# A change to a kernel

A Trainium2 kernel in raw Bass. Each change is traced through the code before it is run; then its result is given, and at the end why.

## The inputs

From the reference program:

~~~python
kernel_name = 'mk_conv_seq_d2_conv_nchw512_80eca2'
~~~

The reference program's inputs, by name, type and shape:

~~~text
x: float32 [8, 512, 32, 32]
L0_conv_Wq: float32 [512, 512]
L0_conv_bq: float32 [512]
L0_conv_Wk: float32 [512, 512]
L0_conv_bk: float32 [512]
L0_conv_Wv: float32 [512, 512]
L0_conv_bv: float32 [512]
L0_conv_Wo: float32 [512, 512]
L0_conv_bo: float32 [512]
L0_conv_gamma: float32 [512]
L0_conv_beta: float32 [512]
L1_conv_gamma: float32 [512]
L1_conv_beta: float32 [512]
L1_conv_w_qkv: float32 [1536, 512]
L1_conv_b_qkv: float32 [1536]
L1_conv_w_proj: float32 [512, 512]
L1_conv_b_proj: float32 [512]
~~~

## The kernel

This version passes the check below. Parts that the changes do not touch are left out, as marked.

~~~python
from contextlib import ExitStack
import numpy as np
import concourse.bass as bass
from concourse import mybir
F32 = mybir.dt.float32
F32R = mybir.dt.float32r
ALU = mybir.AluOpType
ACT = mybir.ActivationFunctionType
AX_X = mybir.AxisListType.X
B, C, N = 8, 512, 1024
P = 128
HEADS = 8
D = C // HEADS
CT = C // P
NT = N // P
HALF = 512
NH = N // HALF
GROUPS = 32
GC = C // GROUPS
EPS = 1e-5
XT_SLOTS = 4
SLOTS = 3
GRAN = 16
HI, LO = 0, 1
THREE = ((HI, HI), (HI, LO), (LO, HI))
class Arena:
    def __init__(self, tensor, size):
        self.tensor, self.size, self.at = tensor, size, 0
    def take(self, *shape):
        n = int(np.prod(shape))
        assert self.at + n <= self.size, (self.at, n, self.size)
        view = self.tensor[:, self.at:self.at + n]
        self.at += n
        if len(shape) > 1:
            names = "abcdef"[:len(shape)]
            view = view.rearrange(f"p ({' '.join(names)}) -> p {' '.join(names)}",
                                  **dict(zip(names[1:], shape[1:])))
        return view
def f(ap):
    return ap.bitcast(F32)
def build(nc, x, wq_t, wv_t, wk, wo_t, bq0, bv0, bk0, bo0, gamma0, beta0, gamma1, beta1, w1, bqkv1, bproj1, out):
    y_dram = nc.dram_tensor("y_dram", [B, C, N], F32).ap()
    xn_dram = nc.dram_tensor("xn_dram", [B, P, 2, CT, N], F32R).ap()
    w1_dram = nc.dram_tensor("w1_dram", [GRAN, P, 2, CT, P], F32R).ap()
    x_v = x.rearrange("b (j p) n -> b p j n", p=P)
    y_v = y_dram.rearrange("b (j p) n -> b p j n", p=P)
    out_v = out.rearrange("b (j p) n -> b p j n", p=P)
    def rows(w):
        return w.rearrange("(j p) m -> p j m", p=P)
    def column(v):
        return v.rearrange("(j p) -> p j", p=P)
    with ExitStack() as ctx:
        def sb(name, shape, dt):
            return ctx.enter_context(nc.sbuf_tensor(name, shape, dt))
        def sem(name):
            return ctx.enter_context(nc.semaphore(name))
        R_SIZE, A_SIZE = 265 * 128, 64 * 256
# ... lines 58 to 87 left out
        probs = a1.take(SLOTS, 2, N)
        res32 = probs[:, 0:2].rearrange("p a h n -> p (a h) n")
        res_end = f(xn[:, 0])
        hi_slot = probs[:, SLOTS - 1].bitcast(F32R)
        y_row = a1.take(N)
# ... lines 93 to 99 left out
        SMALL = 680
# ... lines 101 to 128 left out
        psum = [ctx.enter_context(nc.psum_tensor(f"psum{i}", [P, 2, HALF], F32)) for i in range(4)]
        def bank(i):
            return psum[i // 2][:, i % 2, :]
# ... lines 132 to 173 left out
        y_loaded = [sem("y_loaded0"), sem("y_loaded12"), sem("y_loaded3")]
        k_full = [sem("k_full0"), sem("k_full1")]
        k_free = [sem("k_free0"), sem("k_free1")]
        q_full = [sem("q_full0"), sem("q_full1")]
        q_free = [sem("q_free0"), sem("q_free1")]
        k_copied = sem("k_copied")
        k_step = sem("k_step")
        v_first_full, v_first_done = sem("v_first_full"), sem("v_first_done")
        sums_full, sums_copied = sem("sums_full"), sem("sums_copied")
        sums_inverted = sem("sums_inverted")
        quarters_inverted = sem("quarters_inverted")
        recip_spread = sem("recip_spread")
        turn_full, turn_read = sem("turn_full"), sem("turn_read")
        next_norm_ready = sem("next_norm_ready")
        xn_made = sem("xn_made")
        xn_hi_done = sem("xn_hi_done")
        xn_lo_done = sem("xn_lo_done")
        xn_split = sem("xn_split")
        xn_stored = [sem("xn_stored0"), sem("xn_stored1")]
        xn_loaded = sem("xn_loaded")
        work_full = sem("work_full")
        work_free = sem("work_free")
        qk_hi_done = sem("qk_hi_done")
        max_ready = sem("max_ready")
        max_reduced = sem("max_reduced")
        scores_full = sem("scores_full")
        probs_ready = sem("probs_ready")
        pv_done = sem("pv_done")
        sum_step = sem("sum_step")
        last_sums = sem("last_sums")
        end_added = sem("end_added")
        o_ready = sem("o_ready")
        o_normed = sem("o_normed")
        hid_hi_done = sem("hid_hi_done")
        hid_lo_done = sem("hid_lo_done")
        res_loaded = sem("res_loaded")
        res_scaled = sem("res_scaled")
        out_stored = [sem("out_stored0"), sem("out_stored1")]
        block = ctx.enter_context(nc.Block())
        def wide(v):
            return v.unsqueeze(2).to_broadcast([P, CT, B])
        def group(i):
            return bank(6 + i)[:, 0:CT * B].rearrange("p (j b) -> p j b", b=B)
        gn_root = root_tmp.rearrange("p (j b) -> p j b", b=B)
        T0, U0, A0, RING0 = NT, NT + CT, NT + 2 * CT, NT + 3 * CT
        G_S, T_S, U_S, A_S, SPLITS = NT, NT + CT, NT + 2 * CT, NT + 3 * CT, NT + 4 * CT
        G0 = [min(g, CT - 2) * P for g in range(CT)]
        AHEAD = 3
        U_STEPS = 5
        def ring_bank(t):
            return bank(4 + t % 4)
        def k_bank(half):
            return psum[2 * half][:, 1 - half]
        def max_copy(k):
            return mx[:, k % NH * HALF:(k % NH + 1) * HALF]
        def q_bank(half):
            return psum[3 - half][:, half]
        PAIRS = CT
        QK, MAXES = 2 * NH, NT * NH
        COPIED = tuple(range(3, MAXES - 2, 2))
        Q_OF, K_OF = 0, 1
        QK_ORDER = ((K_OF, 0), (K_OF, 1), (Q_OF, 0), (Q_OF, 1))
        K_STEPS, K_COPIES = 2, 3
        WORK0 = 2 * MAXES
        NEXT = 2 * MAXES
        WORK = PAIRS * NEXT + NT + CT * NH
        assert WORK % 2 == 0 and WORK0 % 2 == 0
        def qk_used(b, p):
            return (b * PAIRS + p + 2) * QK
        def proj_used(b, t, last):
            before = (PAIRS - 1) * NEXT if last else PAIRS * NEXT + NT
            return b * WORK + (WORK0 + before + t)
        FIRST_MADE = NH * CT
        STORED = CT // 2 * 2 * 16
        ONE = 1
        ADDS = 2 * (NT - 1) - 1
        QUARTER = D // 2
        SPREAD = 2 * NH * 2 * 16
        def spreads(b, p):
            return b * PAIRS + p
        NORMED0 = HID0 = ONE + NH
        def slot_row(i):
            return i - SLOTS if i >= SLOTS else NT - SLOTS + (i - NT) % SLOTS
        def proj_tiles(last):
            if last:
                return [(o, half) for half in range(NH) for o in range(CT)]
            return [(o, half) for o in range(CT) for half in range(NH)]
        def end_bank(t):
            i = t % 6
            return (psum[3], psum[0], psum[2])[i // 2][:, i % 2]
        SCALE = 1.0 / float(np.sqrt(D))
        LAST_SUMS = ONE + (B * PAIRS - 1) * ADDS
        class Tally:
            def __init__(self):
                self.base, self.n, self.started = 0, 0, False
            def start(self, b):
                self.base, self.n, self.started = b * WORK, WORK0, True
            def next(self):
                self.n += 1
                return self.base + self.n, bank(6 + self.n % 2)
            def next_pair(self):
                self.n += 2
                return self.base + self.n
            def pair(self, m):
                return self.base + self.n + 2 * (m + 1)
            def skip(self, pairs):
                self.n += 2 * pairs
            def upto(self, n=0):
                return self.base + self.n - n
        def mirror(part, i):
            n = CT - 1 - i
            of = bank(part)[:, 0:n * P].rearrange("p (g c) -> p g c", c=P)
            return gs[:, part, i + 1:CT, i * P:(i + 1) * P], of
        @block.sync
        def _(sp):
# ... lines 289 to 304 left out
            def store_y(b):
                for h in range(NH):
                    sp.wait_ge(y_ready, b * NH * CT + (h + 1) * CT)
                    sp.dma_start(y_v[b, :, :, h * HALF:(h + 1) * HALF], y32[:, h]).then_inc(y_stored[h], 16)
            def x_free(b):
                sp.wait_ge(x_lo_done, (b + 1) * CT)
                sp.wait_ge(ring_full, b * RING0 + NT)
# ... lines 312 to 318 left out
            for h in range(NH):
                sp.wait_ge(y_stored[h], 16 * (B - 1))
            sp.dma_start(y_first, y_v[0]).then_inc(y_first_loaded, 16)
            sp.wait_ge(m_full, B * CT)
            sp.wait_ge(gran_stored, GRAN * 16)
            def pieces(first, n):
                return f(w1_dram[first:first + n].rearrange("g p a j m -> p g (a j m)"))
            def load_stream(slot, first):
                sp.dma_start(f(w_s[:, slot].rearrange("p g a j m -> p g (a j m)")), pieces(first, 2)).then_inc(ws_loaded[slot], 16)
            def load_y(tb, first=False):
                if not first:
                    sp.wait_ge(xn_stored[1], (tb - 1) * STORED)
                sp.dma_start(y_row, y_v[tb, :, 0]).then_inc(y_loaded[0], 16)
            load_stream(1, 0)
            sp.dma_start(f(w_v1.rearrange("p g a j m -> p g (a j m)")), pieces(3 * CT, CT)).then_inc(wv1_loaded, 16)
            load_stream(0, 2)
            store_y(B - 1)
            for h in range(NH):
                sp.wait_ge(y_stored[h], 16 * B)
            for half in out_stored:
                sp.sem_inc(half, ONE)
            sp.sem_inc(recip_spread, ONE)
            def spread(b, p, rows=range(2)):
                sp.wait_ge(quarters_inverted, (spreads(b, p) + 1) * CT)
                sp.wait_ge(o_normed, NORMED0 + (b * PAIRS + p) * NH)
                for k in range(2 * NH):
                    for r in rows:
                        at = k // NH * D + r * QUARTER
                        sp.dma_start(recip[at:at + QUARTER, k % NH], sums4[k * QUARTER:(k + 1) * QUARTER]).then_inc(recip_spread, 16)
            load_y(1, True)
            sp.wait_ge(qk_hi_done, QK)
            load_stream(1, 4)
            def batch1(b, last, stage):
                sp.wait_ge(qk_hi_done, qk_used(b, 0))
                load_stream(0, 6)
                sp.wait_ge(qk_hi_done, qk_used(b, 1))
                load_stream(1, 10 if last else 0)
                if stage:
                    load_y(b + 2)
                spread(b, 0)
                sp.wait_ge(qk_hi_done, qk_used(b, 2))
                load_stream(0, 8)
                if last:
                    sp.dma_start(res_end, y_v[b]).then_inc(res_loaded, 16)
                else:
                    for half in xn_stored:
                        sp.wait_ge(half, (b + 1) * STORED)
                    sp.dma_start(f(xn), f(xn_dram[b + 1])).then_inc(xn_loaded, 16)
                spread(b, 1)
                if not last:
                    sp.wait_ge(qk_hi_done, qk_used(b, 3))
                    load_stream(1, 10)
                spread(b, 2)
                if last:
                    for t, (o, half) in enumerate(proj_tiles(last)):
                        cols = slice(half * HALF, (half + 1) * HALF)
                        sp.wait_ge(work_free, proj_used(b, t + 1, last))
                        sp.dma_start(out_v[b, :, o, cols], res32[:, o, cols]).then_inc(out_stored[o // 2], 16)
                else:
                    sp.wait_ge(sums_full, ONE + (b + 1) * PAIRS)
                    sp.dma_start(res32, y_v[b]).then_inc(res_loaded, 16)
                    spread(b, PAIRS - 1, (1,))
                    for o in range(CT):
                        sp.wait_ge(work_free, proj_used(b, proj_tiles(last).index((o, NH - 1)) + 1, last))
                        sp.dma_start(out_v[b, :, o], res32[:, o]).then_inc(out_stored[o // 2], 16)
                        if o % 2:
                            load_stream(o // 2, 2 + o // 2 * 2)
            with sp.Fori(0, B - 2) as b:
                batch1(b, False, True)
            batch1(B - 2, False, False)
            batch1(B - 1, True, False)
            for half in out_stored:
                sp.wait_ge(half, ONE + (B + 1) * CT // 2 * 16)
        @block.gpsimd
        def _(pool):
            pool.memset(eye_wide, 0.0).then_inc(pool_step, 1)
            pool.memset(eye, 0.0).then_inc(pool_step, 1)
            pool.memset(mask[:, :], 0.0).then_inc(pool_step, 1)
            pool.memset(group_avg, 1.0 / GC).then_inc(pool_step, 1)
            pool.memset(ones64, 1.0).then_inc(pool_step, 1)
            pool.memset(f(ms), 0.0).then_inc(pool_step, 1)
            pool.memset(f(u3), 0.0).then_inc(pool_step, 1)
            pool.wait_ge(pool_step, 7)
            mid = eye_wide[:, C - P:C]
            pool.affine_select(out=mid, in_=mid, compare_op=ALU.not_equal, fill=1.0, base=0,
                               pattern=[[-1, P]], channel_multiplier=1).then_inc(pool_step, 1)
            pool.wait_ge(pool_step, 8)
            pool.affine_select(out=eye, in_=eye, compare_op=ALU.not_equal, fill=1.0, base=0,
                               pattern=[[-1, P]], channel_multiplier=1).then_inc(pool_step, 1)
            for h in range(2):
                pool.wait_ge(pool_step, 9 + h)
                pool.affine_select(out=mask[D * h:D * h + 32, :], in_=mask[D * h:D * h + 32, :],
                                   compare_op=ALU.not_equal, fill=-1.0, base=0,
                                   pattern=[[-1, NT]], channel_multiplier=1).then_inc(pool_step, 1)
            blocks = group_avg.rearrange("p (g c) -> p g c", c=GC)
            pool.wait_ge(pool_step, 11)
            pool.affine_select(out=blocks, in_=blocks, compare_op=ALU.is_ge, fill=0.0, base=0,
                               pattern=[[-GC, P // GC], [0, GC]], channel_multiplier=1).then_inc(pool_step, 1)
# ... lines 417 to 433 left out
            def split_rows(tb):
                pool.dma_start(p_sum, y_v[tb, :, 1:3]).then_inc(y_loaded[1], 16)
                for j in range(CT):
                    pool.wait_ge(xn_hi_done, FIRST_MADE + (tb - 1) * CT + j + 1)
                    pool.tensor_tensor(raw[j].bitcast(F32R), raw[j], f(hi_slot[:, j % 2]), ALU.subtract).then_inc(xn_split, 1)
                    pool.wait_ge(xn_split, (tb - 1) * CT + j + 1)
                    pool.dma_start(f(xn_dram[tb, :, HI, j]), f(hi_slot[:, j % 2])).then_inc(xn_stored[j % 2], 16)
                    pool.dma_start(f(xn_dram[tb, :, LO, j]), raw[j]).then_inc(xn_stored[j % 2], 16)
                    if j == 0:
                        pool.wait_ge(xn_stored[0], (tb - 1) * STORED + STORED // 2)
                        pool.dma_start(y_row, y_v[tb, :, 3]).then_inc(y_loaded[2], 16)
            pool.wait_ge(norm_ready, 1)
            split_rows(1)
            def batch1(b, last, stage):
                for half in xn_stored:
                    pool.wait_ge(half, (b if last else b + 1) * STORED)
                for p in range(PAIRS):
                    last_pair = last and p == PAIRS - 1
                    pairs = b * PAIRS + p
                    for i in range(1, NT):
                        for half in range(1 if last_pair or i == NT - 1 else NH):
                            cols = slice(half * HALF, (half + 1) * HALF)
                            if i == 1 and half == 0 and not last_pair:
                                pool.wait_ge(sums_full, ONE + pairs)
                            pool.wait_ge(probs_ready, ONE + pairs * 2 * NT + 2 * i + half + 1)
# ... lines 459 to 465 left out
            with pool.Fori(0, B - 2) as b:
                batch1(b, False, True)
            batch1(B - 2, False, False)
            batch1(B - 1, True, False)
        @block.scalar
        def _(act):
            def hi(to, of):
                act.activation(to, of, ACT.Copy).then_inc(hi_done, 1)
            def w_hi(w):
                act.wait_ge(w_loaded[w % 2], 16 * (w // 2 + 1))
                act.activation((w_v, w_q, w_o, w_k)[w][:, HI], w32[:, w % 2], ACT.Copy).then_inc(w_hi_done, 1)
            def xt_hi(b, n, first=False):
                act.wait_ge(ring_full, b * RING0 + n + 1)
                if not first or n >= XT_SLOTS:
                    act.wait_ge(xt_used, b * NT + n - XT_SLOTS + 1)
                hi(xt[:, n % XT_SLOTS, HI], ring_bank(n))
            def batch(b, first, last):
                for n in range(0 if first else AHEAD, NT):
                    xt_hi(b, n, first)
                    if 3 <= n < 3 + CT:
                        if n == 3:
                            for h in range(NH):
                                act.wait_ge(x_loaded[h], b * 16 + 16)
                            if not first:
                                act.wait_ge(y_full, b * NH * CT)
                        act.activation(xs[:, HI, n - 3], x32[:, n - 3], ACT.Copy).then_inc(x_hi_done, 1)
# ... lines 492 to 520 left out
                for h in range(NH):
                    act.wait_ge(y_stored[h], b * 16)
                    act.wait_ge(y_counted, b * NH * CT)
                    for o in range(CT):
                        act.wait_ge(y_full, b * NH * CT + h * CT + o + 1)
                        act.activation(y32[:, h, o], bank(o), ACT.Identity, bias=c_vec[:, o:o + 1]).then_inc(y_ready, 1)
                    if h == 0 and not last:
                        for n in range(AHEAD):
                            xt_hi(b + 1, n)
            batch(0, True, False)
            with act.Fori(1, B - 1) as b:
                batch(b, False, False)
            batch(B - 1, False, True)
            work = Tally()
            def norm_first(u):
                j, half = u % CT, u // CT
                cols = slice(half * HALF, (half + 1) * HALF)
                act.activation(xn[:, HI, j, cols], y_first[:, j, cols], ACT.Identity, scale=xn_scale[:, j, 0:1],
                               bias=xn_bias[:, j, 0:1]).then_inc(xn_hi_done, 1)
            def norm_row(tb, j, scale, bias):
                made = FIRST_MADE + (tb - 1) * CT + j + 1
                act.wait_ge(y_loaded[(0, 1, 1, 2)[j]], tb * 16)
                act.activation(raw[j], raw[j], ACT.Identity, scale=scale, bias=bias).then_inc(xn_made, 1)
                act.wait_ge(xn_made, made)
                if j >= 2:
                    act.wait_ge(xn_stored[j % 2], (tb - 1) * STORED + STORED // 2)
                act.activation(hi_slot[:, j % 2], raw[j], ACT.Copy).then_inc(xn_hi_done, 1)
            def q_hi(pair, par, i, made):
                half = QK_ORDER[i][1]
                act.wait_ge(q_full[half], made + 1)
                act.activation(q_hl[:, par, HI, half * HALF:(half + 1) * HALF], q_bank(half), ACT.Identity,
                               bias=bqkv_c[:, pair:pair + 1]).then_inc(qk_hi_done, 1)
            def k_copies(pair, i, made):
                half = QK_ORDER[i][1]
                ps = k_bank(half)
                act.wait_ge(k_full[half], made + 1)
                act.activation(k_hi[half], ps, ACT.Identity,
                               bias=bqkv_c[:, CT + pair:CT + pair + 1]).then_inc(qk_hi_done, 1)
                if half == 0:
                    if not isinstance(made, int):
                        act.wait_ge(k_free[1], made)
                    act.activation(k_raw[:, 0:P], ps[:, 0:P], ACT.Identity, scale=0.0, bias=nbk_c[:, pair:pair + 1])
                else:
                    act.wait_ge(k_free[0], made + 1)
                    act.wait_ge(k_copied, made * K_COPIES + 1)
                    act.activation(k_raw[:, 0:P], k_raw[:, HALF:HALF + P], ACT.Copy).then_inc(k_copied, 1)
                    act.wait_ge(k_copied, made * K_COPIES + 2)
                act.activation(k_raw[:, P:P + HALF], ps, ACT.Copy).then_inc(k_copied, 1)
            def qk_hi(pair, par, i, made):
                if QK_ORDER[i][0] == K_OF:
                    k_copies(pair, i, made)
                else:
                    q_hi(pair, par, i, made)
            def copy_sums(b, p, of):
                pairs = b * PAIRS + p
                act.wait_ge(sums_full, ONE + pairs + 1)
                act.wait_ge(recip_spread, ONE + spreads(b, p) * SPREAD)
                act.activation(sums4, of, ACT.Copy).then_inc(sums_copied, 1)
            def spread_last(b):
                p = PAIRS - 1
                act.wait_ge(quarters_inverted, (spreads(b, p) + 1) * CT)
                act.wait_ge(o_normed, NORMED0 + (b * PAIRS + p) * NH)
                for k in range(2 * NH):
                    at = k // NH * D
                    act.dma_start(recip[at:at + QUARTER, k % NH], sums4[k * QUARTER:(k + 1) * QUARTER]).then_inc(recip_spread, 16)
            def scale_res(b, o, res):
                if o == 0:
                    act.wait_ge(res_loaded, (b + 1) * 16)
                act.activation(res32[:, o], res[:, o], ACT.Identity, scale=bn_scale[:, o:o + 1],
                               bias=res_bias[:, o:o + 1]).then_inc(res_scaled, 1)
            def copy_max(pairs, m):
                k = COPIED.index(m)
                act.wait_ge(work_full, work.pair(m))
                act.wait_ge(max_reduced, NH + pairs * len(COPIED) + k - 1)
                act.activation(max_copy(k), psum[3][:, 1], ACT.Copy).then_inc(work_free, 1)
            def hid_hi(b, pair, h):
                cols = slice(h * HALF, (h + 1) * HALF)
                act.wait_ge(o_normed, NORMED0 + b * PAIRS * NH + pair * NH + h + 1)
                act.activation(hid[:, HI, pair, cols], o32s[:, pair % 2, cols], ACT.Identity,
                               bias=bqkv_c[:, 2 * CT + pair:2 * CT + pair + 1]).then_inc(hid_hi_done, 1)
            act.wait_ge(stats_ready, CT * (B + 1))
            act.activation(bn_scale, bn_mv[:, :, 1], ACT.Sqrt, bias=eps_c).then_inc(root_ready, 1)
            act.wait_ge(gn_averaged, 2)
            act.activation(gn_root, group(1), ACT.Sqrt, bias=eps_c).then_inc(root_ready, 1)
            act.activation(unused, eye[:, 0:CT], ACT.Exp)
            act.sem_inc(probs_ready, ONE)
            act.sem_inc(o_ready, ONE)
            act.sem_inc(sums_copied, ONE)
            act.wait_ge(norm_ready, 1)
            act.wait_ge(y_first_loaded, 16)
            for u in range(FIRST_MADE):
                norm_first(u)
            for i in range(QK):
                qk_hi(0, 0, i, 0)
            for i in range(NT):
                act.wait_ge(v_first_full, i + 1)
                act.activation(v_t[:, i], bank(i % CT), ACT.Copy).then_inc(v_first_done, 1)
                if i % 2:
                    norm_row(1, i // 2, xn_scale[:, i // 2, 1:2], xn_bias[:, i // 2, 1:2])
            def batch1(b, last, stage):
                work.start(b)
                for p in range(PAIRS):
                    more = p < PAIRS - 1 or not last
                    par, pairs = (p + 1) % 2, b * PAIRS + p
                    for i in range(QK):
# ... lines 626 to 630 left out
                    for i in range(NT):
# ... lines 632 to 660 left out
                                    act.wait_ge((sum_step, last_sums)[half], (LAST_SUMS, 0)[half] + max(before, 1))
                            act.activation(probs[:, i % SLOTS, :, cols], psum[half][:, :, :], ACT.Exp,
                                           scale=SCALE).then_inc(probs_ready, 1)
                        if p and more and i == 0:
                            copy_sums(b, p - 1, psum[2][:, 0])
                        if not more:
                            if i == 0:
                                for h in range(NH):
                                    hid_hi(b, p - 2, h)
                            if i == 2:
                                copy_sums(b, p - 1, psum[3][:, 0])
                            if i == NT - 1:
                                for h in range(NH):
                                    hid_hi(b, p - 1, h)
                    if more:
                        work.skip(MAXES)
                    act.wait_ge(hid_lo_done, ONE + pairs * NH)
                    act.wait_ge(pv_done, ONE + (pairs + 1) * NT)
                    act.activation(o32s[:, p % 2], psum[2][:, :, :].rearrange("p a n -> p (a n)"), ACT.Copy).then_inc(o_ready, 1)
                if not last:
                    for h in range(NH):
                        if h == 1:
                            copy_sums(b, PAIRS - 1, psum[1][:, 0])
                        hid_hi(b, PAIRS - 2, h)
                def norm_rows(js):
                    for j in js:
                        norm_row(b + 2, j, next_norm[:, 0, j:j + 1], next_norm[:, 1, j:j + 1])
                if stage:
                    act.wait_ge(sum_step, ONE + (b * PAIRS + PAIRS - 1) * ADDS + 2 * (2 * SLOTS - 1))
                    act.wait_ge(next_norm_ready, 2 * b + 2)
                    norm_rows(range(1))
                if last:
                    act.wait_ge(sum_step, LAST_SUMS + NT - 1)
                    act.wait_ge(last_sums, NT - 1)
                    for o in range(CT):
                        scale_res(b, o, res_end)
                else:
                    spread_last(b)
                for h in range(NH):
                    hid_hi(b, PAIRS - 1, h)
                if not last:
                    for o in range(CT):
                        scale_res(b, o, res32)
                if stage:
                    norm_rows(range(1, CT))
            with nc.Fori(0, B - 2, engines=[act.engine], hint_back_edge=True) as b:
                batch1(b, False, True)
            batch1(B - 2, False, False)
            batch1(B - 1, True, False)
        @block.vector
        def _(dve):
            def split_w(w):
                to = (w_v, w_q, w_o, w_k)[w]
                dve.wait_ge(w_hi_done, w + 1)
                dve.tensor_tensor(to[:, LO], w32[:, w % 2], f(to[:, HI]), ALU.subtract).then_inc(w_lo_done, 1)
            def split_last(js):
                dve.wait_ge(w_hi_done, 4)
                for j in js:
                    dve.tensor_tensor(w_k[:, LO, j], w32[:, 1, j], f(w_k[:, HI, j]), ALU.subtract).then_inc(w_lo_done, 1)
            dve.wait_ge(consts_ready, 1)
            FIRST, STEPS = 4, 1
            def lo(to, of, hi_part):
                dve.tensor_tensor(to, of, f(hi_part), ALU.subtract).then_inc(lo_done, 1)
            def xt_lo(b, n):
                dve.wait_ge(hi_done, b * SPLITS + n + 1)
                to = xt[:, n % XT_SLOTS]
                lo(to[:, LO], ring_bank(n), to[:, HI])
            steps = FIRST + B * STEPS
            def then(ins):
                nonlocal steps
                steps += 1
                ins.then_inc(dve_step, 1)
                dve.wait_ge(dve_step, steps)
            def channel_stats(j):
                dve.wait_ge(y_counted, B * NH * CT - CT + j + 1)
                dve.bn_aggr(bn_mv[:, j], stats[:, j].rearrange("p a k -> p (a k)")).then_inc(stats_ready, 1)
                dve.bn_aggr(mean_var[:, j, B - 1], stats[:, j, (B - 1) * NH:B * NH].rearrange("p a k -> p (a k)")).then_inc(stats_ready, 1)
                dve.wait_ge(stats_ready, CT * (B - 1) + 2 * (j + 1))
                then(dve.tensor_scalar(centred[:, j], mean_var[:, j, :, 0], bn_mv[:, j, 0:1], None, ALU.subtract))
            def batch_stats(b):
                for j in range(CT):
                    dve.bn_aggr(mean_var[:, j, b], stats[:, j, b * NH:(b + 1) * NH].rearrange("p a k -> p (a k)")).then_inc(stats_ready, 1)
            def batch(b, first, last):
# ... lines 744 to 778 left out
                def t_lo(o):
                    dve.wait_ge(hi_done, b * SPLITS + T_S + o + 1)
                    lo(ts[:, LO, o], stage32[:, o % 2], ts[:, HI, o])
                for o in range(CT):
                    dve.wait_ge(ring_full, b * RING0 + T0 + o + 1)
                    if not first or o >= 2:
                        dve.wait_ge(lo_done, b * SPLITS + (T_S + o - 1 if o >= 2 else 0))
                    dve.scalar_tensor_tensor(out=stage32[:, o % 2], in0=bias_rows[:, 1], scalar=s_col[:, o:o + 1],
# ... lines 787 to 819 left out
                def a_lo(g):
                    dve.wait_ge(hi_done, b * SPLITS + A_S + g + 1)
                    lo(a_s[:, LO, g], stage32[:, g % 2], a_s[:, HI, g])
# ... lines 823 to 840 left out
                for h in range(NH):
                    for o in range(CT):
                        dve.wait_ge(y_ready, b * NH * CT + h * CT + o + 1)
                        if first or last:
                            to = stats[:, o, b * NH + h, :]
                        else:
                            to = stats[:, o, bass.ds(b * NH + h, 1), :].rearrange("p a k -> p (a k)")
                        dve.bn_stats(to, y32[:, h, o]).then_inc(y_counted, 1)
                        if last and h == 1:
# ... lines 850 to 853 left out
                            else:
                                channel_stats(o - 1)
                    if h == 0 and not last:
                        for n in range(AHEAD):
                            xt_lo(b + 1, n)
            batch(0, True, False)
            with dve.Fori(1, B - 1) as b:
                batch(b, False, False)
            batch(B - 1, False, True)
            def inverse_root(root, v, tmp):
                then(dve.reciprocal(root, root))
                then(dve.tensor_tensor(tmp, root, root, ALU.mult))
                then(dve.scalar_tensor_tensor(out=tmp, in0=v, scalar=EPS, in1=tmp, op0=ALU.add, op1=ALU.mult))
                then(dve.tensor_scalar(tmp, tmp, -0.5, 1.5, ALU.mult, ALU.add))
                then(dve.tensor_tensor(root, root, tmp, ALU.mult))
# ... lines 869 to 895 left out
            def q_lo(pair, par, i, made):
                half = QK_ORDER[i][1]
                cols = slice(half * HALF, (half + 1) * HALF)
                dve.wait_ge(qk_hi_done, made * QK + i + 1)
                dve.scalar_tensor_tensor(out=q_hl[:, par, LO, cols], in0=q_bank(half), scalar=bqkv_c[:, pair:pair + 1],
                                         in1=f(q_hl[:, par, HI, cols]), op0=ALU.add,
                                         op1=ALU.subtract).then_inc(q_free[half], 1)
            def k_steps(par, i, made):
                half = QK_ORDER[i][1]
                ps, old = k_bank(half), k_raw[:, 0:HALF]
                cols = slice(half * HALF, (half + 1) * HALF)
                hi, lo = k_hl[:, par, HI, cols], k_hl[:, par, LO, cols]
                count = (made * NH + half) * K_STEPS
                dve.wait_ge(k_copied, made * K_COPIES + 1 + 2 * half)
                dve.tensor_tensor(hi, ps, old, ALU.subtract).then_inc(k_step, 1)
                dve.wait_ge(k_step, count + 1)
                dve.tensor_tensor(old, old, f(hi), ALU.add).then_inc(k_step, 1)
                dve.wait_ge(k_step, count + 2)
                dve.tensor_tensor(lo, ps, old, ALU.subtract).then_inc(k_free[half], 1)
            def qk_lo(pair, par, i, made):
                if QK_ORDER[i][0] == K_OF:
                    k_steps(par, i, made)
                else:
                    q_lo(pair, par, i, made)
            def max_tile(m, of=psum[3]):
                half, tile = m // NT, m % NT
                dve.wait_ge(work_full, work.pair(m))
                dve.reduce_max(max2[:, :, tile, half], of[:, :, :], AX_X).then_inc(work_free, 2)
            def first_head_max(m):
                half, tile = m // NT, m % NT
                dve.wait_ge(work_full, work.pair(m))
                dve.reduce_max(max2[:, 0, tile, half:half + 1], psum[3][:, 0], AX_X).then_inc(work_free, 1)
            def copied_max(m):
                half, tile = m // NT, m % NT
                dve.wait_ge(work_free, work.pair(m))
                dve.reduce_max(max2[:, 1, tile, half:half + 1], f(max_copy(COPIED.index(m))), AX_X).then_inc(max_reduced, 1)
            def max_join(copied):
                work.skip(MAXES)
                dve.wait_ge(work_free, work.upto())
                dve.wait_ge(max_reduced, copied)
                dve.reduce_max(max_cols[:, :, 0:NT], max2, AX_X).then_inc(max_ready, 1)
            def max_rows(pairs):
                dve.wait_ge(turn_full, pairs + 1)
                dve.wait_ge(scores_full, pairs * 2 * NT)
                dve.tensor_tensor(mx.rearrange("p (j t) -> p j t", j=NT), psum[0][:, 0, 0:P].unsqueeze(1).to_broadcast([P, NT, P]),
                                  mask[:, :].unsqueeze(2).to_broadcast([P, NT, P]), ALU.mult).then_inc(turn_read, 1)
            def v_tile(b, i):
                n, ps = work.next()
                dve.wait_ge(work_full, n)
                if i == 0:
                    dve.wait_ge(pv_done, ONE + b * PAIRS * NT)
                dve.tensor_copy(v_t[:, i], ps).then_inc(work_free, 1)
            def invert_sums(b, p, first, n):
                pairs = b * PAIRS + p
                if first == 0:
                    dve.wait_ge(sums_copied, ONE + pairs + 1)
                for piece in range(first, first + n):
                    part = sums4[:, piece * P:(piece + 1) * P]
                    dve.reciprocal(part, part).then_inc(quarters_inverted, 1)
            def invert_last(h):
                pairs = (B - 1) * PAIRS + PAIRS - 1
                if h == 0:
                    dve.wait_ge(sums_full, ONE + pairs + 1)
                    dve.wait_ge(o_normed, NORMED0 + pairs * NH)
                dve.reciprocal(recip[:, h], psum[1][:, h]).then_inc(sums_inverted, 1)
            def normalise(b, p, h, end=False):
                pairs = b * PAIRS + p
                cols = slice(h * HALF, (h + 1) * HALF)
                if h == 0:
                    dve.wait_ge(o_ready, ONE + pairs + 1)
                if end:
                    dve.wait_ge(sums_inverted, h + 1)
                elif h == 0:
                    dve.wait_ge(recip_spread, ONE + (spreads(b, p) + 1) * SPREAD)
                o32 = o32s[:, p % 2, cols]
                dve.tensor_tensor(o32, o32, recip[:, h], ALU.mult).then_inc(o_normed, 1)
            def add_last(i, pairs):
                if i == 1:
                    dve.wait_ge(sums_full, ONE + pairs)
                dve.wait_ge(probs_ready, ONE + pairs * 2 * NT + 2 * i + 2)
                if i > 1:
                    dve.wait_ge(last_sums, i - 1)
                cols = slice(HALF, N)
                dve.tensor_tensor(p_sum[:, :, cols], probs[:, 0, :, cols] if i == 1 else p_sum[:, :, cols],
                                  probs[:, i % SLOTS, :, cols], ALU.add).then_inc(last_sums, 1)
            def end_add(pairs):
                cols = slice(HALF, N)
                dve.wait_ge(probs_ready, ONE + (pairs + 1) * 2 * NT)
                dve.wait_ge(sum_step, ONE + pairs * ADDS + ADDS - 1)
                dve.tensor_tensor(p_sum[:, :, cols], p_sum[:, :, cols], probs[:, (NT - 1) % SLOTS, :, cols],
                                  ALU.add).then_inc(end_added, 1)
            def hid_lo(b, pair, h):
                cols = slice(h * HALF, (h + 1) * HALF)
                dve.wait_ge(hid_hi_done, b * PAIRS * NH + pair * NH + h + 1)
                dve.scalar_tensor_tensor(out=hid[:, LO, pair, cols], in0=o32s[:, pair % 2, cols],
                                         scalar=bqkv_c[:, 2 * CT + pair:2 * CT + pair + 1],
                                         in1=f(hid[:, HI, pair, cols]), op0=ALU.add, op1=ALU.subtract).then_inc(hid_lo_done, 1)
# ... lines 993 to 1017 left out
            def batch1(b, last, stage):
                work.start(b)
                for p in range(PAIRS):
                    more = p < PAIRS - 1 or not last
                    par, pairs = (p + 1) % 2, b * PAIRS + p
                    def next_qk(i):
                        if more:
                            qk_lo((p + 1) % PAIRS, par, i, pairs + 1)
                    max_rows(pairs)
                    next_qk(0)
                    if p >= 2:
                        for h in range(NH):
                            normalise(b, p - 2, h)
                    if not more:
                        end_add(pairs - 1)
                    next_qk(1)
# ... lines 1034 to 1041 left out
                    if more:
# ... lines 1043 to 1054 left out
                        max_join(NH + (pairs + 1) * len(COPIED))
                        if p < PAIRS - 2 or not last:
                            end_add(pairs)
                    else:
# ... lines 1059 to 1067 left out
                if last:
                    for h in range(NH):
                        invert_last(h)
                        normalise(b, PAIRS - 1, h, True)
                        hid_lo(b, PAIRS - 1, h)
                else:
# ... lines 1074 to 1088 left out
                for t, (o, half) in enumerate(proj_tiles(last)):
# ... lines 1090 to 1094 left out
                    dve.wait_ge(res_scaled, b * CT + o + 1)
                    dve.tensor_tensor(res32[:, o, cols], ps, res32[:, o, cols], ALU.add).then_inc(work_free, 1)
            with nc.Fori(0, B - 2, engines=[dve.engine], hint_back_edge=True) as b:
                batch1(b, False, True)
            batch1(B - 2, False, False)
            batch1(B - 1, True, False)
        @block.tensor
        def _(pe):
            def product(to, pairs):
                for i, (w, m) in enumerate(pairs):
                    last = pe.matmul(to, w, m, start=(i == 0), stop=(i == len(pairs) - 1))
                return last
            def transpose_x(b, n, first=False):
                if n % (NT // NH) == 0:
                    pe.wait_ge(x_loaded[n // (NT // NH)], b * 16 + 16)
                if n >= 4 or not first:
                    pe.wait_ge(lo_done, b * SPLITS + n - 3)
                for j in range(CT):
                    last = pe.transpose(ring_bank(n)[:, j * P:(j + 1) * P], x32[:, j, n * P:(n + 1) * P], eye)
                last.then_inc(ring_full, 1)
            def four_tiles(to, split0, bank_free, stationary, moving, done, weights=0):
                def step(o, j):
                    for i, (w, m) in enumerate(THREE):
                        last = pe.matmul(to(o), stationary(w, j, o), moving(m, j), start=(j == 0 and i == 0),
                                         stop=(j == CT - 1 and i == 2))
                    return last
# ... lines 1121 to 1132 left out
            def batch(b, first, last_batch):
                def gram(n):
                    pe.wait_ge(lo_done, b * SPLITS + n + 1)
                    for g in range(CT):
                        if n == 0 and not first:
                            pe.wait_ge(y_ready, b * NH * CT - CT + g + 1)
                        for i, (w, m) in enumerate(THREE):
# ... lines 1140 to 1157 left out
                def transpose_g(part, i):
                    to = mirror(part, i)[1]
                    for k in range(i + 1, CT):
                        last = pe.transpose(to[:, k - i - 1], f(gs[:, part, i, k * P:(k + 1) * P]), eye)
                    return last
                def t_product(o, j):
                    for i, (w, m) in enumerate(THREE):
                        last = pe.matmul(ring_bank(T0 + o), gs[:, w, j, o * P:(o + 1) * P], w_v[:, m, j],
                                         start=(j == 0 and i == 0), stop=(j == CT - 1 and i == 2))
                    return last
# ... lines 1168 to 1193 left out
                for o in range(CT):
                    pe.wait_ge(lo_done, b * SPLITS + T_S + o + 1)
                    for g in range(CT):
# ... lines 1197 to 1204 left out
                        if o == CT - 1:
                            pe.matmul(bank(g)[:, 0:P], u3[:, part], bq3[:, part],
                                      start=False, stop=True).then_inc(m_full, 1)
                for g in range(CT):
                    pe.wait_ge(m_split, b * 2 * CT + 2 * g + 2)
# ... lines 1210 to 1219 left out
                for o in range(CT):
                    last = pe.matmul(bank(3)[:, 2 * o:2 * o + 2], row2[0:2, o * P:(o + 1) * P], ones64[0:2, 0:2],
                                     start=True, stop=True)
                last.then_inc(c_full, 1)
                def c_read(o):
                    if o == 3:
                        pe.wait_ge(c_ready, b + 1)
                four_tiles(bank, b * SPLITS + A_S, c_read, lambda w, j, o: a_s[:, w, j, o * P:(o + 1) * P],
                           lambda m, j: xs[:, m, j, 0:HALF], y_full)
                if not last_batch:
                    for n in range(AHEAD):
                        transpose_x(b + 1, n)
# ... lines 1232 to 1235 left out
            pe.wait_ge(consts_ready, 1)
            batch(0, True, False)
            with pe.Fori(1, B - 1) as b:
                batch(b, False, False)
            batch(B - 1, False, True)
            for i, of in enumerate((x1_mean, gn_in)):
                pe.wait_ge(gn_moved, i + 1)
                pe.matmul(bank(6 + i)[:, 0:CT * B], group_avg, of.rearrange("p j b -> p (j b)"),
                          start=True, stop=True).then_inc(gn_averaged, 1)
            work = Tally()
            def next_tile():
                n, ps = work.next()
                if work.started or work.n > 2:
                    pe.wait_ge(work_free, n - 2)
                return ps
            def qk_tile(slot, i, before=lambda j: None):
                of, half = QK_ORDER[i]
                cols = slice(half * HALF, (half + 1) * HALF)
                to = (q_bank, k_bank)[of](half)
                for j in range(CT):
                    before(j)
                    for k, (w, m) in enumerate(THREE):
                        last = pe.matmul(to, w_s[:, slot, of, w, j], xn[:, m, j, cols], start=(j == 0 and k == 0),
                                         stop=(j == CT - 1 and k == 2))
                last.then_inc((q_full, k_full)[of][half], 1)
            def max_tile(par, m, to=psum[3], ahead=2):
                half, tile = m // NT, m % NT
                n = work.next_pair()
                if work.started or 2 * m >= ahead:
                    pe.wait_ge(work_free, n - ahead)
                for h in range(2):
                    rows_ = slice(h * D, (h + 1) * D)
                    last = pe.matmul(to[:, h], q_hl[rows_, par, HI, tile * P:(tile + 1) * P],
                                     k_hi[half][rows_, :], start=True, stop=True)
                last.then_inc(work_full, 2)
            def max_turn(pairs):
                pe.wait_ge(max_ready, pairs + 1)
                pe.transpose(psum[0][:, 0, 0:P], max_cols.rearrange("p h t -> p (h t)"), eye).then_inc(turn_full, 1)
            def v_tile(i):
                product(next_tile(), [(xn[:, m, j, i * P:(i + 1) * P], w_v1[:, :, w, j])
                                      for j in range(CT) for w, m in THREE]).then_inc(work_full, 1)
# ... lines 1277 to 1309 left out
            def sums(pairs, quarters=None, last=False):
# ... lines 1311 to 1318 left out
                for k in range(2 * NH):
                    h, half = k // NH, k % NH
                    to = psum[1][h * D:(h + 1) * D, half] if wide else quarters[k * QUARTER:(k + 1) * QUARTER]
                    of = end_sum[:, h] if last and half == 0 else p_sum[:, h, half * HALF:(half + 1) * HALF]
                    done = pe.matmul(to, ones64[:, 0:D if wide else QUARTER], of, start=True, stop=True)
                done.then_inc(sums_full, 1)
            pe.sem_inc(pv_done, ONE)
# ... lines 1326 to 1354 left out
            def batch1(b, last):
                work.start(b)
                loads = b * ((PAIRS + 2) // 2)
                for p in range(PAIRS):
                    more = p < PAIRS - 1 or not last
                    par, pairs = p % 2, b * PAIRS + p
                    def next_qk(i):
                        if more:
                            if i == 0:
                                slot = p % 2
                                pe.wait_ge(ws_loaded[slot], (loads + p // 2 + 1 + slot) * 16)
                                if p == PAIRS - 1:
                                    pe.wait_ge(xn_loaded, (b + 1) * 16)
                            if i == 1:
                                pe.wait_ge(o_ready, ONE + pairs)
                            if i == 2:
                                pe.wait_ge(work_free, work.upto())
                            qk_tile(p % 2, i)
                    made = [0]
                    def next_max():
                        m = made[0]
                        made[0] += 1
                        if more:
                            if m == 0:
                                pe.wait_ge(qk_hi_done, (pairs + 2) * QK - 1)
                                pe.wait_ge(q_free[0], pairs + 2)
                            if m == 1:
                                pe.wait_ge(qk_hi_done, (pairs + 2) * QK)
                            max_tile(1 - par, m)
                    if p:
                        next_qk(0)
                    max_turn(pairs)
                    if not p:
                        next_qk(0)
                    next_qk(1)
# ... lines 1390 to 1392 left out
                    for i in range(NT):
                        scores(pairs, par, i, more)
                        if p and more and i == 0:
                            pe.wait_ge(k_free[1], pairs + 2)
                            sums(pairs - 1, psum[2][:, 0])
                        if not more and i == 2:
                            sums(pairs - 1, psum[3][:, 0])
                        next_max()
# ... lines 1401 to 1405 left out
                def proj_steps(to, o, half, js, before_last=lambda: None):
                    cols = slice(half * HALF, (half + 1) * HALF)
                    slot, piece = o // 2, o % 2
                    for j in js:
                        if j == CT - 1:
                            before_last()
                        for k, (w, m) in enumerate(THREE):
                            done = pe.matmul(to, w_s[:, slot, piece, w, j], hid[:, m, j, cols], start=(j == 0 and k == 0),
                                             stop=(j == CT - 1 and k == 2))
                    return done
                def hid_made(pairs, half):
                    pe.wait_ge(hid_lo_done, HID0 + (b * PAIRS + pairs) * NH - (NH - 1 - half))
                tiles = proj_tiles(last)
                if last:
# ... lines 1420 to 1424 left out
                    for t in range(CT):
                        work.next()
                        proj_steps(end_bank(t), *tiles[t], range(CT - 2))
                        if t == 0:
                            sums(b * PAIRS + PAIRS - 1, last=True)
                    hid_made(PAIRS - 1, NH - 1)
                    for t in range(CT):
# ... lines 1432 to 1445 left out
                else:
# ... lines 1447 to 1450 left out
                    for o, half in tiles:
                        if o == 0:
                            hid_made(PAIRS - 1, half)
                        if half == 0 and o % 2 == 0:
                            pe.wait_ge(ws_loaded[o // 2], (loads + 3 + o // 2) * 16)
                        proj_steps(next_tile(), o, half, range(CT), lambda: o or hid_made(PAIRS, half)).then_inc(work_full, 1)
            with nc.Fori(0, B - 1, engines=[pe.engine], hint_back_edge=True) as b:
                batch1(b, False)
            batch1(B - 1, True)
def kernel(**inputs):
    import numpy as _np
# ... lines 1462 to 1480 left out
    for name, v in host.items():
        v = _np.ascontiguousarray(v)
        arrays[name] = v
        args.append(nc.dram_tensor(name, v.shape, _mybir.dt.from_np(v.dtype), kind="ExternalInput").ap())
    args.append(nc.dram_tensor("out", (B, C, N), F32, kind="ExternalOutput").ap())
# ... lines 1486 to 1489 left out
~~~

## The check

Each version is built for the chip and then run in the instruction-level simulator with its race detector on. The run must end, and the outputs must be finite and agree with the reference within bounds. A version can fail by a data race, a semaphore race, a deadlock, NaN or inf, wrong values, a read of memory that it has not written, or a refusal by the build. The simulator fills memory that was never written with NaN and refuses most reads of bytes that still belong to an earlier tile. The race detector takes semaphore waits and drains, with what follows from them, as order. Queue order serves between TensorE's matmuls and transposes, except in the row-tile case below; on another engine it does not order a compute instruction's write after an earlier compute instruction's read, whatever the distance. It also counts as data races, when nothing orders them, two engines on one PSUM bank and 32-partition quadrant, reads included; two matmuls from different row tiles of one tiling mode into one bank and quadrant; and two Pool instructions in which different Q7 cores both read or both write the same 16 partitions, the cores being counted from each operand's start partition. A wait on an engine's compute instruction covers its earlier compute instructions. Most reads of SBUF or PSUM bytes last written under another tensor's name are refused, padding included.

## Change 1, to the kernel above

~~~diff
--- before.py
+++ after.py
@@ -206,7 +206,7 @@
         o_normed = sem("o_normed")
         hid_hi_done = sem("hid_hi_done")
         hid_lo_done = sem("hid_lo_done")
-        res_loaded = sem("res_loaded")
+        res_loaded = [sem("res_loaded0"), sem("res_loaded1")]
         res_scaled = sem("res_scaled")
         out_stored = [sem("out_stored0"), sem("out_stored1")]
         block = ctx.enter_context(nc.Block())
@@ -359,7 +359,7 @@
                 sp.wait_ge(qk_hi_done, qk_used(b, 2))
                 load_stream(0, 8)
                 if last:
-                    sp.dma_start(res_end, y_v[b]).then_inc(res_loaded, 16)
+                    sp.dma_start(res_end, y_v[b]).then_inc(res_loaded[0], 16)
                 else:
                     for half in xn_stored:
                         sp.wait_ge(half, (b + 1) * STORED)
@@ -376,8 +376,9 @@
                         sp.dma_start(out_v[b, :, o, cols], res32[:, o, cols]).then_inc(out_stored[o // 2], 16)
                 else:
                     sp.wait_ge(sums_full, ONE + (b + 1) * PAIRS)
-                    sp.dma_start(res32, y_v[b]).then_inc(res_loaded, 16)
                     spread(b, PAIRS - 1, (1,))
+                    for o in range(0, CT, 2):
+                        sp.dma_start(res32[:, o:o + 2], y_v[b, :, o:o + 2]).then_inc(res_loaded[o // 2], 16)
                     for o in range(CT):
                         sp.wait_ge(work_free, proj_used(b, proj_tiles(last).index((o, NH - 1)) + 1, last))
                         sp.dma_start(out_v[b, :, o], res32[:, o]).then_inc(out_stored[o // 2], 16)
@@ -583,9 +584,9 @@
                 for k in range(2 * NH):
                     at = k // NH * D
                     act.dma_start(recip[at:at + QUARTER, k % NH], sums4[k * QUARTER:(k + 1) * QUARTER]).then_inc(recip_spread, 16)
-            def scale_res(b, o, res):
-                if o == 0:
-                    act.wait_ge(res_loaded, (b + 1) * 16)
+            def scale_res(b, o, res, last=False):
+                if o == 0 or (o == 2 and not last):
+                    act.wait_ge(res_loaded[o // 2], (b + 1) * 16)
                 act.activation(res32[:, o], res[:, o], ACT.Identity, scale=bn_scale[:, o:o + 1],
                                bias=res_bias[:, o:o + 1]).then_inc(res_scaled, 1)
             def copy_max(pairs, m):
@@ -693,7 +694,7 @@
                     act.wait_ge(sum_step, LAST_SUMS + NT - 1)
                     act.wait_ge(last_sums, NT - 1)
                     for o in range(CT):
-                        scale_res(b, o, res_end)
+                        scale_res(b, o, res_end, True)
                 else:
                     spread_last(b)
                 for h in range(NH):
~~~

### Trace

1. The diff, in order.
   - `res_loaded` becomes a list of two semaphores, which adds one semaphore.
   - SP, last batch: the `res_end` load increments `res_loaded[0]`.
   - SP, other batches: the one `res32` load from `y_v[b]` is replaced by two loads of `res32[:, o:o + 2]` for o = 0 and 2. They increment `res_loaded[0]` and `res_loaded[1]`, and are placed after `spread(b, PAIRS - 1, (1,))` instead of before it.
   - ACT, `scale_res`: gains `last=False`; it waits on `res_loaded[o // 2]` at o = 0, and at o = 2 unless `last`.
   - ACT, last batch: the call passes `True`.

2. Coverage of bytes. `res32` is `probs[:, 0:2]` seen as [128, 4, 1024]. `range(0, CT, 2)` with CT = 4 gives o = 0 and 2, so the loads write rows 0 and 1, then rows 2 and 3. Sources are `y_v[b, :, 0:2]` and `y_v[b, :, 2:4]`, with the same j index on both sides. All four rows are written, each once. Both sides have shape [128, 2, 1024] in F32, with partition in dim 0 and a contiguous last dim. No cast takes place, so an SP issue is legal. `y_v[tb, :, 1:3]` on the Pool queue already slices the same tensor in this form with a loop register.

3. Semaphore values outside the last batch. For b = 0, ACT waits `res_loaded[0] >= 16` before rows 0 and 1, and `res_loaded[1] >= 16` before rows 2 and 3. Each semaphore has received exactly one DMA's 16. For b = 3 the waits are for 64 on each, after four loads of 16. For b = 6, which is `batch1(B - 2, ...)`, they are for 112 on each. Rows 1 and 3 carry no wait of their own, but each belongs to the DMA waited for just before on the same engine, and a full increment of 16 means all its data has landed.

4. Last batch, b = 7. ACT waits `res_loaded[0] >= 128`. Increments are 7 × 16 = 112 from batches 0 to 6 plus 16 from the `res_end` load, which makes 128. `res_loaded[1]` stays at 112. Would any wait ask for 128 there? At o = 2 the condition is `o == 2 and not last`, and the call passes `True`, so no wait is made. The single `res_end` DMA covers all four rows, so the wait at o = 0 is sufficient.

5. Can partial increments of two DMAs meet one wait? The Trainium skill's DMA page warns that two DMAs in flight on one semaphore can satisfy a threshold early. Here the two halves use separate semaphores. Across batches, batch b + 1's load on either semaphore is issued after SP waited on `work_free` for all four o of batch b. DVE gives those after `dve.wait_ge(res_scaled, b * CT + o + 1)`, for o up to 3, and ACT increments `res_scaled` after its own `res_loaded` waits. So both waits of batch b have passed before the next increment is issued. The same chain holds from b = 6 to the `res_end` load.

6. Does moving the load behind `spread` make a cycle? `spread(b, 3, (1,))` waits `quarters_inverted >= (4b + 4) * 4` and `o_normed >= NORMED0 + (4b + 3) * 2`. For b = 0 these are 16 and 3 + 6 = 9. The first comes from DVE's `invert_sums`, which follows ACT's `copy_sums(b, PAIRS - 1, psum[1][:, 0])`; the second comes from normalising pair 2. In ACT's program, `copy_sums` for pair 3 and `hid_hi` for pair 2 stand before any `scale_res`.

7. DVE lines 1074 to 1088 are left out, so the place of `invert_sums` there is unseen. Could DVE need `res_scaled` before it inverts? ACT's `spread_last(b)` holds the same two waits and stands before `scale_res(b, o, res32)` in both versions. ACT thus already needs those events before it gives any `res_scaled` of this batch, so DVE cannot require `res_scaled` first in the base. The delayed load therefore waits for nothing that depends on it. The only printed wait on `res_loaded` is in `scale_res`; whether a left-out line names it is not visible.

8. ACT's half of the spread. `recip_spread` gets 4 DMAs × 16 from SP with rows `(1,)` and 4 × 16 from ACT, making 128 = SPREAD. The count is unchanged. SP's spread is merely issued earlier relative to the load, and its own two waits guard the read of `sums4` and the overwrite of `recip`. DVE's normalise waits for the full `ONE + (spreads + 1) * SPREAD`, so it is not tied to which engine's DMAs come first.

9. Overwriting probs. The load still stands after `sp.wait_ge(sums_full, ONE + (b + 1) * PAIRS)`. For b = 0 that is 5: ONE plus four `sums`. The final `sums` of the batch comes after the pair's score and PV work on PE. Its internal waits on the adders are left out, but the load now only starts later than before, with added waits, so no protection is removed. `hi_slot` is probs slot 2, while `res32` covers slots 0 and 1, so `norm_row` on ACT writes elsewhere during the load.

10. Does anything touch `res32` before the later load lands? ACT's `scale_res` reads and writes row o in place after the wait. DVE's projection add on `res32[:, o, cols]` waits on `res_scaled`. The SP store of row o waits on `work_free` for tile (o, 1). For row 2 the chain is load 2, `res_loaded[1]`, ACT scale, `res_scaled >= 4b + 3`, DVE add, store. It is complete.

11. Does the next batch's Exp into probs slots 0 and 1 have a guard against the loads? The loads are complete before `scale_res`, which ACT executes before its next batch. The exp guard on `out_stored` is in left-out lines and untouched; the `out_stored` counts are unchanged at two stores per half per batch. The y rows in DRAM were waited for by `sp.wait_ge(y_stored[h], 16 * B)` on the same queue before the loop.

12. Weighing. No printed line yields a race, a cycle or a wrong count. The riskiest new access is ACT's read of `res32[:, 2]`, loaded by the second DMA. It is closed by `act.wait_ge(res_loaded[o // 2], (b + 1) * 16)` at o = 2. The remaining doubt is in the unseen lines. The forecast is that the version passes.

Verdict before the run: it passes the check (chance of passing: 94 in 100).

### Result

The version passed the check.

## Why change 1 passed

A near version failed with a semaphore race:

~~~text
SemaphoreRace: Activation (I-2725) waits for semaphore $192 res_loaded >= 16, which can be met by SP (I-254) (incremented it to 16) and also by SP (I-259) (incremented it to 32): on hardware the wait may pass after either.
~~~

From that version to this one:

~~~diff
--- before.py
+++ after.py
@@ -207,5 +207,5 @@
         hid_hi_done = sem("hid_hi_done")
         hid_lo_done = sem("hid_lo_done")
-        res_loaded = sem("res_loaded")
+        res_loaded = [sem("res_loaded0"), sem("res_loaded1")]
         res_scaled = sem("res_scaled")
         out_stored = [sem("out_stored0"), sem("out_stored1")]
@@ -360,5 +360,5 @@
                 load_stream(0, 8)
                 if last:
-                    sp.dma_start(res_end, y_v[b]).then_inc(res_loaded, 16)
+                    sp.dma_start(res_end, y_v[b]).then_inc(res_loaded[0], 16)
                 else:
                     for half in xn_stored:
@@ -379,5 +379,5 @@
                     spread(b, PAIRS - 1, (1,))
                     for o in range(0, CT, 2):
-                        sp.dma_start(res32[:, o:o + 2], y_v[b, :, o:o + 2]).then_inc(res_loaded, 16)
+                        sp.dma_start(res32[:, o:o + 2], y_v[b, :, o:o + 2]).then_inc(res_loaded[o // 2], 16)
                     for o in range(CT):
                         sp.wait_ge(work_free, proj_used(b, proj_tiles(last).index((o, NH - 1)) + 1, last))
@@ -587,5 +587,5 @@
             def scale_res(b, o, res, last=False):
                 if o == 0 or (o == 2 and not last):
-                    act.wait_ge(res_loaded, (b * 2 + o // 2 + 1) * 16)
+                    act.wait_ge(res_loaded[o // 2], (b + 1) * 16)
                 act.activation(res32[:, o], res[:, o], ACT.Identity, scale=bn_scale[:, o:o + 1],
                                bias=res_bias[:, o:o + 1]).then_inc(res_scaled, 1)
~~~

The weak place is the split load. SP issues two DMAs into `res32[:, o:o + 2]` back to back, with no wait between them. In the near version both increment the single `res_loaded`, and ACT's first wait is `(b * 2 + o // 2 + 1) * 16`, which is 16 at b = 0, o = 0.

The message names exactly this. The wait for 16 "can be met by SP (I-254)" and "also by SP (I-259)", which takes the count to 32. These are likely the two halves' loads. The Trainium skill's DMA page gives the chip's reason: each engine posts its own +1, so with two DMAs in flight on one semaphore, early completions of the second can fill the first's count. ACT could then scale rows that have not landed. That outcome on a chip was not run.

The passing version gives each half its own count: `.then_inc(res_loaded[o // 2], 16)` against `act.wait_ge(res_loaded[o // 2], (b + 1) * 16)`. Across batches the reuse is ordered by the chain `res_loaded` wait, `res_scaled`, DVE's `work_free`, and SP's wait `proj_used(...)` before each store. So each semaphore has only one load in flight.

Moving the load behind `spread` makes no cycle, because `spread_last(b)` already holds ACT on the same two conditions before `scale_res`.

The trace in hindsight. The forecast was right. Step 5 decided it, and it named the hazard that the near version's message shows. Steps 3 and 4 recount correctly: 16, 64, 112 and 128.

Step 11 is false in "two stores per half per batch". The last batch makes eight stores, four per half, and the final wait of ONE + 18 × 16 = 289 agrees with 7 × 2 + 4 = 18. The conclusion about the next batch is unaffected.

Step 2's "with a loop register" for `y_v[tb, :, 1:3]` rests on left-out lines, since the printed call is `split_rows(1)`. Steps 7, 9 and 11 also lean on left-out lines. The pass settles, for the simulator, the doubts about a cycle in DVE's hidden code and about a hidden use of `res_loaded`.

To carry over. When one DMA is split into several issued without a wait between them, check that each part has its own semaphore or that every intermediate threshold can be met by only one of them. Then check that the next increment of each semaphore is ordered after the previous wait or after the increments that this wait counted.
